# Layer 1: input split for the next trip moved into the current trip, with bank waits across trips and a starting credit on the evacuation semaphores

A Trainium2 kernel in raw Bass, reviewed for correctness before it was run.

## The reference

~~~python
import numpy as np
import jax
import jax.numpy as jnp
def _softmax(x, axis=-1):
    return jax.nn.softmax(x, axis=axis)
def _gelu(x):
    return jax.nn.gelu(x, approximate=True)
def _silu(x):
    return jax.nn.silu(x)
def _sigmoid(x):
    return jax.nn.sigmoid(x)
def _layernorm(x, axis=-1, eps=1e-05):
    m = jnp.mean(x, axis=axis, keepdims=True)
    v = jnp.var(x, axis=axis, keepdims=True)
    return (x - m) / jnp.sqrt(v + eps)
def _scatter_add(tgt, idx, src, axis=0):
    return tgt.at[idx].add(src)
def _segment_sum(src, seg, n):
    return jax.ops.segment_sum(src, seg, n)
kernel_name = 'mk_adj_resnorm_d4_adj_r2_2de0ff'
def setup_inputs(seed: int=0):
    np.random.seed(seed)
    _w = jnp.asarray
    def _rec_inputs():
        import jax
        import jax.numpy as jnp
        _gk = jax.random.key(seed)
        x = -0.0002928 + 1 * jax.random.normal(jax.random.fold_in(_gk, 1), (8, 1024, 128), jnp.float32)
        _a = jax.random.bernoulli(jax.random.fold_in(_gk, 2), 0.0078125, (1024, 1024))
        _af = _a.astype(jnp.float32)
        adj = _af
        return (x, adj)
    x, adj = _rec_inputs()
    def _L0_gnn_setup():
        import jax, jax.numpy as jnp
        import numpy as np
        B, N, C, D = (8, 1024, 128, 128)
        NEG = -1e+16
        key = jax.random.key(seed)
        k1, k2, k3, k4, k5 = jax.random.split(key, 5)
        inputs = jax.random.normal(k1, (B, N, C), dtype=jnp.float32)
        graph = jax.random.bernoulli(k2, 0.5, (N, N)).astype(jnp.float32)
        W = jax.random.normal(k3, (C, D), dtype=jnp.float32) * (1.0 / np.sqrt(C))
        b_lin = jax.random.normal(k4, (D,), dtype=jnp.float32) * 0.02
        b = jax.random.normal(k5, (D,), dtype=jnp.float32)
        return {'inputs': inputs, 'graph': graph, 'W': W, 'b_lin': b_lin, 'b': b}
    _L0_gnn_all = _L0_gnn_setup()
    _L0_gnn_in = {k: v for k, v in _L0_gnn_all.items() if k in ('W', 'b_lin', 'b')}
    del _L0_gnn_all
    def _L1_gnn_setup():
        import jax, jax.numpy as jnp
        import numpy as np
        N = 2048
        NFEAT, NHID, NCLASS = (128, 256, 128)
        B = 4
        def _slconv(x, adj, S, W):
            support = jnp.einsum('bnf,fh->bnh', x, W)
            weighting = adj * S
            return jnp.einsum('nm,bmh->bnh', weighting, support)
        key = jax.random.key(seed)
        ks = jax.random.split(key, 6)
        x = jax.random.normal(ks[0], (B, N, NFEAT), dtype=jnp.float32)
        adj = jax.random.uniform(ks[1], (N, N), dtype=jnp.float32)
        S = jnp.ones((N, N), dtype=jnp.float32)
        W1 = jax.random.normal(ks[2], (NFEAT, NHID), dtype=jnp.float32) / np.sqrt(NFEAT)
        W2 = jax.random.normal(ks[3], (NHID, 2 * NHID), dtype=jnp.float32) / np.sqrt(NHID)
        W3 = jax.random.normal(ks[4], (2 * NHID, NCLASS), dtype=jnp.float32) / np.sqrt(2 * NHID)
        return {'x': x, 'adj': adj, 'S': S, 'W1': W1, 'W2': W2, 'W3': W3}
    _L1_gnn_all = _L1_gnn_setup()
    _L1_gnn_in = {k: v for k, v in _L1_gnn_all.items() if k in ('W1', 'W2', 'W3')}
    del _L1_gnn_all
    def _L2_gnn_setup():
        import jax, jax.numpy as jnp
        import numpy as np
        EPS = 1e-05
        def _batchnorm(x, gamma, beta):
            mu = jnp.mean(x, axis=0)
            var = jnp.var(x, axis=0)
            return (x - mu) * jax.lax.rsqrt(var + EPS) * gamma + beta
        key = jax.random.key(seed)
        ks = jax.random.split(key, 4)
        b, n, d, h, o = (32, 1024, 128, 256, 128)
        features = jax.random.normal(ks[0], (b, n, d), dtype=jnp.float32)
        A = jax.random.uniform(ks[1], (n, n), dtype=jnp.float32)
        lim1 = float(np.sqrt(6.0 / (d + h)))
        W1 = jax.random.uniform(ks[2], (h, d), minval=-lim1, maxval=lim1, dtype=jnp.float32)
        b1 = jnp.zeros((h,), jnp.float32)
        lim2 = float(np.sqrt(6.0 / (h + o)))
        W2 = jax.random.uniform(ks[3], (o, h), minval=-lim2, maxval=lim2, dtype=jnp.float32)
        b2 = jnp.zeros((o,), jnp.float32)
        g1 = jnp.ones((h,), jnp.float32)
        be1 = jnp.zeros((h,), jnp.float32)
        g2 = jnp.ones((o,), jnp.float32)
        be2 = jnp.zeros((o,), jnp.float32)
        return {'features': features, 'A': A, 'W1': W1, 'b1': b1, 'g1': g1, 'be1': be1, 'W2': W2, 'b2': b2, 'g2': g2, 'be2': be2}
    _L2_gnn_all = _L2_gnn_setup()
    _L2_gnn_in = {k: v for k, v in _L2_gnn_all.items() if k in ('W1', 'b1', 'g1', 'be1', 'W2', 'b2', 'g2', 'be2')}
    del _L2_gnn_all
    def _L3_gnn_setup():
        import jax, jax.numpy as jnp
        import numpy as np
        B, N, IN_DIM, OUT_DIM, H = (2, 2048, 128, 128, 4)
        HEAD_DIM = OUT_DIM // H
        EDGE_P = 0.01
        key = jax.random.key(seed)
        k1, k2, k3 = jax.random.split(key, 3)
        h = jax.random.normal(k1, (B, N, IN_DIM), dtype=jnp.float32)
        W = jax.random.normal(k2, (IN_DIM, 3 * OUT_DIM), dtype=jnp.float32) / np.sqrt(IN_DIM)
        adj = (jax.random.uniform(k3, (N, N)) < EDGE_P).astype(jnp.float32)
        adj = jnp.maximum(adj, jnp.eye(N, dtype=jnp.float32))
        return {'h': h, 'W': W, 'adj': adj}
    _L3_gnn_all = _L3_gnn_setup()
    _L3_gnn_in = {k: v for k, v in _L3_gnn_all.items() if k in ('W',)}
    del _L3_gnn_all
    return {'x': x, 'adj': adj, 'L0_gnn_W': _L0_gnn_in['W'], 'L0_gnn_b_lin': _L0_gnn_in['b_lin'], 'L0_gnn_b': _L0_gnn_in['b'], 'L1_gnn_W1': _L1_gnn_in['W1'], 'L1_gnn_W2': _L1_gnn_in['W2'], 'L1_gnn_W3': _L1_gnn_in['W3'], 'L2_gnn_W1': _L2_gnn_in['W1'], 'L2_gnn_b1': _L2_gnn_in['b1'], 'L2_gnn_g1': _L2_gnn_in['g1'], 'L2_gnn_be1': _L2_gnn_in['be1'], 'L2_gnn_W2': _L2_gnn_in['W2'], 'L2_gnn_b2': _L2_gnn_in['b2'], 'L2_gnn_g2': _L2_gnn_in['g2'], 'L2_gnn_be2': _L2_gnn_in['be2'], 'L3_gnn_W': _L3_gnn_in['W']}
def reference(x, adj, L0_gnn_W, L0_gnn_b_lin, L0_gnn_b, L1_gnn_W1, L1_gnn_W2, L1_gnn_W3, L2_gnn_W1, L2_gnn_b1, L2_gnn_g1, L2_gnn_be1, L2_gnn_W2, L2_gnn_b2, L2_gnn_g2, L2_gnn_be2, L3_gnn_W):
    import jax
    import jax.numpy as jnp
    def _L0_gnn_ref(inputs, graph, W, b_lin, b):
        import jax, jax.numpy as jnp
        import numpy as np
        B, N, C, D = (8, 1024, 128, 128)
        NEG = -1e+16
        h = jnp.einsum('bnc,cd->bnd', inputs, W) + b_lin
        scores = jnp.einsum('bnd,bmd->bnm', h, h) * graph[None, :, :]
        scores = jnp.where(scores == 0.0, NEG, scores)
        attention = jax.nn.softmax(scores, axis=2)
        return jnp.einsum('bnm,bmd->bnd', attention, h) + b
    def _L1_gnn_ref(x, adj, S, W1, W2, W3):
        import jax, jax.numpy as jnp
        import numpy as np
        N = 2048
        NFEAT, NHID, NCLASS = (128, 256, 128)
        B = 4
        def _slconv(x, adj, S, W):
            support = jnp.einsum('bnf,fh->bnh', x, W)
            weighting = adj * S
            return jnp.einsum('nm,bmh->bnh', weighting, support)
        h = jax.nn.relu(_slconv(x, adj, S, W1))
        h = jax.nn.relu(_slconv(h, adj, S, W2))
        return _slconv(h, adj, S, W3)
    def _L2_gnn_ref(features, A, W1, b1, g1, be1, W2, b2, g2, be2):
        import jax, jax.numpy as jnp
        import numpy as np
        EPS = 1e-05
        def _batchnorm(x, gamma, beta):
            mu = jnp.mean(x, axis=0)
            var = jnp.var(x, axis=0)
            return (x - mu) * jax.lax.rsqrt(var + EPS) * gamma + beta
        b, n, d = features.shape
        A_norm = A + jnp.eye(n, dtype=A.dtype)
        deg = jnp.sum(A_norm, axis=0) + jnp.sum(A_norm, axis=1) - jnp.diagonal(A_norm)
        dinv = jax.lax.rsqrt(deg)
        A_hat = A_norm * dinv[:, None] * dinv[None, :]
        agg = jnp.einsum('nm,bmd->bnd', A_hat, features)
        x = agg.reshape(-1, d)
        h = jax.nn.relu(_batchnorm(x @ W1.T + b1, g1, be1))
        out = h @ W2.T + b2
        out = _batchnorm(out, g2, be2)
        return out.reshape(b, n, -1)
    def _L3_gnn_ref(h, W, adj):
        import jax, jax.numpy as jnp
        import numpy as np
        B, N, IN_DIM, OUT_DIM, H = (2, 2048, 128, 128, 4)
        HEAD_DIM = OUT_DIM // H
        EDGE_P = 0.01
        Bn, Nn, _ = h.shape
        qkv = h @ W
        qkv = qkv.reshape(Bn, Nn, 3, H, HEAD_DIM).transpose(2, 0, 3, 1, 4)
        q, k, v = (qkv[0], qkv[1], qkv[2])
        mask = jnp.where(adj == 0, -jnp.inf, 0.0)
        scores = jnp.einsum('bhid,bhjd->bhij', q, k) / np.sqrt(HEAD_DIM) + mask
        attn = jax.nn.softmax(scores, axis=-1)
        out = jnp.einsum('bhij,bhjd->bhid', attn, v)
        return out.transpose(0, 2, 1, 3).reshape(Bn, Nn, OUT_DIM)
    x = _layernorm(x + _L0_gnn_ref(x, adj, L0_gnn_W, L0_gnn_b_lin, L0_gnn_b), axis=-1)
    x = _layernorm(x + _L1_gnn_ref(x, adj, adj, L1_gnn_W1, L1_gnn_W2, L1_gnn_W3), axis=-1)
    x = _layernorm(x + _L2_gnn_ref(x, adj, L2_gnn_W1, L2_gnn_b1, L2_gnn_g1, L2_gnn_be1, L2_gnn_W2, L2_gnn_b2, L2_gnn_g2, L2_gnn_be2), axis=-1)
    x = _layernorm(x + _L3_gnn_ref(x, L3_gnn_W, adj), axis=-1)
    return x
_drawn_inputs = setup_inputs
def setup_inputs(seed=0):
    import zlib
    import numpy as np
    out = dict(_drawn_inputs(seed))
    spreads = {'L2_gnn_b1': (0.0, 0.1),
     'L2_gnn_g1': (1.0, 0.2),
     'L2_gnn_be1': (0.0, 0.1),
     'L2_gnn_b2': (0.0, 0.1),
     'L2_gnn_g2': (1.0, 0.2),
     'L2_gnn_be2': (0.0, 0.1)}
    factors = {}
    for name, (base, spread) in spreads.items():
        noise = np.random.default_rng([zlib.crc32(name.encode()), seed]).standard_normal(out[name].shape)
        drawn = base * np.exp(spread * noise) if base else spread * noise
        out[name] = jnp.asarray(drawn.astype(out[name].dtype))
    for name, factor in factors.items():
        out[name] = (out[name] * factor).astype(out[name].dtype)
    return out
~~~

## The kernel before

This version passed the check below.

Parts that the change does not touch are left out, as marked.

~~~python
from contextlib import ExitStack
import concourse.bass as bass
import concourse.mybir as mybir
F32 = mybir.dt.float32
F32R = mybir.dt.float32r
BF16 = mybir.dt.bfloat16
ALU = mybir.AluOpType
ACT = mybir.ActivationFunctionType
AX = mybir.AxisListType
P = 128
NB = 8
N = 1024
NT = N // P
C = 128
BANK = 512
HALVES = N // BANK
BC = NT * C
NEG = -1e16
NO_EDGE = -1e30
EPS = 1e-5
def as_f32(ap):
    return ap.bitcast(F32)
class Mem:
    def __init__(self, nc, ctx, tag):
        self.nc, self.ctx, self.tag = nc, ctx, tag
    def sb(self, name, shape, dt=F32):
        return self.ctx.enter_context(self.nc.sbuf_tensor(f"{self.tag}_{name}", shape, dt))
    def ps(self, name, shape, dt=F32):
        return self.ctx.enter_context(self.nc.psum_tensor(f"{self.tag}_{name}", shape, dt))
    def sem(self, name):
        return self.ctx.enter_context(self.nc.semaphore(f"{self.tag}_{name}"))
class Keep:
    pass
def setup(nc, x, adj, keep):
    with ExitStack() as ctx:
# ... lines 36 to 46 left out
        def _(sp):
            for t in range(NT):
                sp.dma_start(a_f[:, t, :], adj[t * P:(t + 1) * P, :]).then_inc(adj_in[t], 16)
            for b in range(NB):
                sp.dma_start(keep.x_all[:, b * BC:(b + 1) * BC].rearrange("p (t c) -> p t c", c=C),
                             x[b].rearrange("(t p) c -> p t c", p=P)).then_inc(x_in, 16)
            sp.wait_ge(x_in, 16 * NB)
        @block.gpsimd
        def _(pool):
# ... lines 56 to 83 left out
class RowNorm:
# ... lines 85 to 110 left out
    def pool(self, nc, pool, y, out, n, slot):
# ... lines 112 to 114 left out
        nc.gpsimd.tensor_tensor(self.ve[:, slot, :], var, self.consts[:, 0, :], ALU.add).then_inc(self.pool_own, 1)
        nc.gpsimd.tensor_tensor(y, y, mean[:, :, None].broadcast_to(shape), ALU.subtract).then_inc(self.pool_own, 1)
        pool.wait_ge(self.pool_own, 2 + 3 * n + 2)
        nc.gpsimd.tensor_tensor(self.rstd[:, slot, :], self.ve[:, slot, :], self.consts[:, 1, :], ALU.pow).then_inc(self.pool_own, 1)
# ... lines 119 to 121 left out
def walk(eng, steps, lead, tail, step):
    def where(b, par, first, last):
# ... lines 124 to 129 left out
        return at
    def graph(b, par, first=False, last=False):
        for st in range(steps):
            step(where(b, par, first, last), st)
# ... lines 134 to 142 left out
def layer0(nc, W, b_lin, b_out, keep):
    PAIRS = NT // 2
    PW = 2 * P
    PREP = 6
    STEPS = NT
    with ExitStack() as ctx:
# ... lines 149 to 174 left out
        CREDIT = {"t_done": 2, "et_ps1": 4, "et_done0": 1, "et_done1": 1, "v_ps": 2, "o_ps": 2, "y_done": 1, "x_left": 1}
        w_in = s["w_in"]
        block = ctx.enter_context(nc.Block())
        def done(eng, name, count):
            eng.wait_ge(s[name], count + CREDIT.get(name, 0))
        def free(eng, name, use):
            eng.wait_ge(s[name], use + 1)
# ... lines 182 to 252 left out
        def _(act):
            def prepare(b, par, j):
# ... lines 255 to 257 left out
                if kind == 0:
                    nc.scalar.copy(xT[:, part], pX[:]).then_inc(s["x_left"], 1)
                elif kind == 1:
                    nc.scalar.activation(hT[:, part], pX[:], ACT.Identity, bias=bl[:]).then_inc(s["hT_done"], 1)
                    act.wait_ge(s["hT_done"], b * HALVES + n + 1)
                    nc.scalar.copy(hT_hi[par][:, part], hT[:, part]).then_inc(s["hi_done"], 1)
                else:
                    nc.scalar.copy(h_n[par][:, 4 * n:4 * n + 4, :].rearrange("p t c -> p (t c)"), pX[:]).then_inc(s["x_left"], 1)
# ... lines 266 to 294 left out
        def _(pool):
# ... lines 296 to 300 left out
            def take_x(b, par, first):
                if not first:
                    pool.wait_ge(s["x_ps"], (b - 1) * PREP + 2)
                    pool.wait_ge(s["xb_done"], b)
                nc.gpsimd.tensor_copy(xc[:], keep.x_all[:, bass.ds(b * BC, BC)]).then_inc(s["x_cur"], 1)
                pool.wait_ge(s["x_cur"], b + 1)
                if not first:
# ... lines 308 to 320 left out
        def _(dve):
# ... lines 322 to 342 left out
            def finish(b, par, ib):
                two = slice(2 * ib, 2 * ib + 2)
                nc.vector.reciprocal(rinv[:, two], rsum[:, two]).then_inc(s["rinv_done"], 1)
                dve.wait_ge(s["rinv_done"], b * PAIRS + ib + 1)
# ... lines 347 to 357 left out
            def step(at, st):
# ... lines 359 to 362 left out
                if ahead := at(st + 3):
                    no_edge(*ahead)
                if (behind := at(st - 2)) and behind[2] % 2 == 1:
                    finish(behind[0], behind[1], behind[2] // 2)
                if 0 <= st < PREP and (later := at(st + STEPS)):
                    prepare(later[0], later[1], st)
            for j in range(PREP):
                prepare(0, 0, j)
            walk(dve, STEPS, 3, 3, step)
class Order:
    def __init__(self, jobs):
        self.jobs = jobs
        self.index = {j: n for n, (j, _) in enumerate(jobs)}
        self.trip = {"p": len(jobs), "a": sum("a" in e for _, e in jobs), "d": sum("d" in e for _, e in jobs)}
    def bank(self, job):
        return self.index[job] % 8
    def count(self, who, job):
        n = self.index[job] + 1
        return n if who == "p" else sum(who in e for _, e in self.jobs[:n])
    def before(self, job, back=8):
        n = self.index[job] - back
        return self.jobs[n] if n >= 0 else None
def split_weights(nc, dve, pairs, sem):
    for n, (w, hi, lo) in enumerate(pairs):
        nc.vector.tensor_copy(hi, w).then_inc(sem, 1)
        dve.wait_ge(sem, 2 * n + 1)
        nc.vector.tensor_tensor(lo, w, as_f32(hi), ALU.subtract).then_inc(sem, 1)
def layer1(nc, W1, W2, W3, keep):
    H1, H2 = W1.shape[1], W2.shape[1]
    B1, B2 = H1 // P, H2 // P
    G = 2
    jobs = []
    for g in range(G):
        jobs += [(("y1", g, n), "ad") for n in range(HALVES)]
    for g in range(G):
        jobs += [(("h1", g, n), "ad") for n in range(NT // 2)]
    for g in range(G):
        jobs += [(("y2", g, c, n), "ad") for n in range(HALVES) for c in range(B1)]
    def h2_jobs(g, n):
        return [(("h2", g, n, q), "a" if q % 2 == 0 else "d") for q in range(B2)]
    def s3_job(g, n):
        return [(("s3", g, n), "ad")]
    jobs += h2_jobs(0, 0) + h2_jobs(1, 0) + s3_job(0, 0) + h2_jobs(0, 1) + s3_job(1, 0) + h2_jobs(1, 1)
    jobs += s3_job(0, 1) + s3_job(1, 1)
    for g in range(G):
        jobs += [(("z", g, n), "a") for n in range(HALVES)]
    for g in range(G):
        jobs += [(("o", g, n), "d") for n in range(HALVES)]
    order = Order(jobs)
    ap, dp, pp = order.trip["a"], order.trip["d"], order.trip["p"]
    with ExitStack() as ctx:
        m = Mem(nc, ctx, "l1")
        w1_f, w2_f = m.sb("w1_f", [P, H1]), m.sb("w2_f", [P, B1 * H2])
        w1_hi, w1_lo = m.sb("w1_hi", [P, H1], F32R), m.sb("w1_lo", [P, H1], F32R)
        w2_hi, w2_lo = m.sb("w2_hi", [P, B1 * H2], F32R), m.sb("w2_lo", [P, B1 * H2], F32R)
        w3 = m.sb("w3", [P, B2, C])
        n_hi, n_lo = ([m.sb(f"n_{k}{g}", [P, NT * H1], F32R) for g in range(G)] for k in ("hi", "lo"))
        f_hi, f_lo = ([m.sb(f"f_{k}{g}", [P, B1 * N], F32R) for g in range(G)] for k in ("hi", "lo"))
        h2t = [m.sb(f"h2t{g}", [P, B2, BANK]) for g in range(G)]
        zt = m.sb("zt", [P, G, HALVES, BANK])
        y = m.sb("y", [P, 2, NT // 2, C])
        norm = RowNorm(m, NT // 2)
        ps = [m.ps(f"ps{k}", [P, BANK]) for k in range(8)]
        s = {n: m.sem(n) for n in ("w_in", "w_split", "x_hi", "x_lo", "filled", "act_out", "dve_out")}
        filled, act_out, dve_out = s["filled"], s["act_out"], s["dve_out"]
        block = ctx.enter_context(nc.Block())
        def bank(job):
            return ps[order.bank(job)]
        @block.sync
        def _(sp):
            sp.dma_start(w1_f[:], W1).then_inc(s["w_in"], 16)
            sp.dma_start(w2_f[:].rearrange("p (k h) -> p k h", h=H2), W2.rearrange("(k p) h -> p k h", p=P)).then_inc(s["w_in"], 16)
            sp.dma_start(w3[:], W3.rearrange("(k p) h -> p k h", p=P)).then_inc(s["w_in"], 16)
        @block.tensor
        def _(pe):
            pe.wait_ge(s["w_split"], 4)
            with pe.Fori(0, NB // G) as r:
                def emptied(job):
                    by = dict(order.jobs)[job]
                    if "d" in by:
                        pe.wait_ge(dve_out, r * dp + order.count("d", job))
                    else:
                        pe.wait_ge(act_out, r * ap + order.count("a", job))
                def free(job):
                    before = order.before(job)
                    if before:
                        emptied(before[0])
                def over_nodes(job, g, col, n):
                    free(job)
                    width = H1 if job[0] == "y2" else C
                    for t in range(NT):
                        at = t * width + col
                        for k, v in enumerate((n_hi[g], n_lo[g])):
                            last = nc.tensor.matmul(bank(job)[:], v[:, at:at + P], keep.a2t[:, t, n * BANK:(n + 1) * BANK],
                                                    start=t == 0 and k == 0, stop=t == NT - 1 and k == 1)
                    last.then_inc(filled, 1)
                def h2(g, n):
                    for q in range(B2):
                        job = ("h2", g, n, q)
                        free(job)
                        for c in range(B1):
                            for k, (w, f) in enumerate(((w2_hi, f_hi), (w2_hi, f_lo), (w2_lo, f_hi))):
                                last = nc.tensor.matmul(bank(job)[:], w[:, c * H2 + q * P:c * H2 + (q + 1) * P],
                                                        f[g][:, c * N + n * BANK:c * N + (n + 1) * BANK],
                                                        start=c == 0 and k == 0, stop=c == B1 - 1 and k == 2)
                        last.then_inc(filled, 1)
                def s3(g, n):
                    job = ("s3", g, n)
                    free(job)
                    emptied(("h2", g, n, B2 - 2))
                    emptied(("h2", g, n, B2 - 1))
                    for t in range(4):
                        for q in range(B2):
                            last = nc.tensor.matmul(bank(job)[:, t * P:(t + 1) * P], h2t[g][:, q, t * P:(t + 1) * P], w3[:, q, :],
                                                    start=q == 0, stop=q == B2 - 1)
                    last.then_inc(filled, 1)
                for g in range(G):
                    pe.wait_ge(s["x_lo"], r * G + g + 1)
                    for n in range(HALVES):
                        over_nodes(("y1", g, n), g, 0, n)
                for g in range(G):
                    for n in range(NT // 2):
                        job = ("h1", g, n)
                        free(job)
                        emptied(("y1", g, n // 2))
                        for t in (2 * n, 2 * n + 1):
                            for k, (f, w) in enumerate(((f_hi, w1_hi), (f_hi, w1_lo), (f_lo, w1_hi))):
                                last = nc.tensor.matmul(bank(job)[:, (t % 2) * H1:(t % 2 + 1) * H1], f[g][:, t * P:(t + 1) * P], w[:],
                                                        start=k == 0, stop=k == 2)
                        last.then_inc(filled, 1)
                for g in range(G):
                    emptied(("h1", g, NT // 2 - 1))
                    for n in range(HALVES):
                        for c in range(B1):
                            over_nodes(("y2", g, c, n), g, c * P, n)
                emptied(("y2", 0, B1 - 1, HALVES - 1))
                h2(0, 0)
                emptied(("y2", 1, B1 - 1, HALVES - 1))
                h2(1, 0)
                s3(0, 0)
                h2(0, 1)
                s3(1, 0)
                h2(1, 1)
                s3(0, 1)
                s3(1, 1)
                for g in range(G):
                    emptied(("s3", g, HALVES - 1))
                    for n in range(HALVES):
                        over_nodes(("z", g, n), g, 0, n)
                for g in range(G):
                    for n in range(HALVES):
                        job = ("o", g, n)
                        free(job)
                        emptied(("z", g, n))
                        for t in range(4):
                            last = nc.tensor.transpose(bank(job)[:, t * P:(t + 1) * P], zt[:, g, n, t * P:(t + 1) * P], keep.ident[:])
                        last.then_inc(filled, 1)
        @block.scalar
        def _(act):
            with act.Fori(0, NB // G) as r:
                def out(dst, job, func=ACT.Copy):
                    act.wait_ge(filled, r * pp + order.count("p", job))
                    nc.scalar.activation(dst, bank(job)[:], func).then_inc(act_out, 1)
                for job, by in order.jobs:
                    if "a" not in by:
                        continue
                    kind, g, n = job[0], job[1], job[-1]
                    if kind == "y1":
                        out(f_hi[g][:, n * BANK:(n + 1) * BANK], job)
                    elif kind == "h1":
                        out(n_hi[g][:, n * BANK:(n + 1) * BANK], job, ACT.Relu)
                    elif kind == "y2":
                        at = job[2] * N + n * BANK
                        out(f_hi[g][:, at:at + BANK], job)
                    elif kind == "h2":
                        out(h2t[g][:, n, :], job, ACT.Relu)
                    elif kind == "s3":
                        out(n_hi[g][:, n * BANK:(n + 1) * BANK], job)
                    elif kind == "z":
                        out(zt[:, g, n, :], job)
        @block.gpsimd
        def _(pool):
            norm.pool_init(nc, pool)
            with pool.Fori(0, NB // G) as r:
                for g in range(G):
                    for n in range(HALVES):
                        x_half = keep.x_all[:, bass.ds((r * G + g) * BC + n * BANK, BANK)].rearrange("p (t c) -> p t c", c=C)
                        norm.pool(nc, pool, y[:, n], x_half, (r * G + g) * HALVES + n, n)
        @block.vector
        def _(dve):
            dve.wait_ge(s["w_in"], 48)
            split_weights(nc, dve, ((w1_f[:], w1_hi[:], w1_lo[:]), (w2_f[:], w2_hi[:], w2_lo[:])), s["w_split"])
            with dve.Fori(0, NB // G) as r:
                def low(dst, hi, job):
                    dve.wait_ge(act_out, r * ap + order.count("a", job))
                    nc.vector.tensor_tensor(dst, bank(job)[:], as_f32(hi), ALU.subtract).then_inc(dve_out, 1)
                def low_relu(dst, hi, job):
                    dve.wait_ge(act_out, r * ap + order.count("a", job))
                    nc.vector.scalar_tensor_tensor(out=dst, in0=bank(job)[:], scalar=0.0, in1=as_f32(hi),
                                                   op0=ALU.max, op1=ALU.subtract).then_inc(dve_out, 1)
                for g in range(G):
                    x_g = keep.x_all[:, bass.ds((r * G + g) * BC, BC)]
                    nc.vector.tensor_copy(n_hi[g][:, 0:BC], x_g).then_inc(s["x_hi"], 1)
                    dve.wait_ge(s["x_hi"], r * G + g + 1)
                    nc.vector.tensor_tensor(n_lo[g][:, 0:BC], x_g, as_f32(n_hi[g][:, 0:BC]), ALU.subtract).then_inc(s["x_lo"], 1)
                for job, by in order.jobs:
                    if "d" not in by:
                        continue
                    kind, g, n = job[0], job[1], job[-1]
                    part = slice(n * BANK, (n + 1) * BANK)
                    if kind == "y1":
                        low(f_lo[g][:, part], f_hi[g][:, part], job)
                    elif kind == "h1":
                        low_relu(n_lo[g][:, part], n_hi[g][:, part], job)
                    elif kind == "y2":
                        at = job[2] * N + n * BANK
                        low(f_lo[g][:, at:at + BANK], f_hi[g][:, at:at + BANK], job)
                    elif kind == "h2":
                        dve.wait_ge(filled, r * pp + order.count("p", job))
                        nc.vector.tensor_scalar(h2t[g][:, n, :], bank(job)[:], 0.0, None, ALU.max).then_inc(dve_out, 1)
                    elif kind == "s3":
                        low(n_lo[g][:, part], n_hi[g][:, part], job)
                    elif kind == "o":
                        x_half = keep.x_all[:, bass.ds((r * G + g) * BC + n * BANK, BANK)]
                        dve.wait_ge(filled, r * pp + order.count("p", job))
                        group = (r * G + g) * HALVES + n
                        norm.wait_slot(dve, group)
                        nc.vector.tensor_tensor(y[:, n].rearrange("p t c -> p (t c)"), bank(job)[:], x_half, ALU.add).then_inc(dve_out, 1)
                        dve.wait_ge(dve_out, r * dp + order.count("d", job))
                        norm.vector(nc, dve, y[:, n], group, n)
def layer2_graph(nc, W1, W2, keep, l2):
    with ExitStack() as ctx:
        m = Mem(nc, ctx, "l2g")
        H = W1.shape[0]
        KH = H // P
        w1, w2 = m.sb("w1", [P, KH, C]), m.sb("w2", [P, H])
        wt_f = m.sb("wt_f", [P, 2 * H])
        ones = m.sb("ones", [P, P])
        expo = m.sb("expo", [P, NT])
        rows, cols, diag, deg = (m.sb(n, [P, NT]) for n in ("rows", "cols", "diag", "deg"))
        dpart = m.sb("dpart", [P, NT])
        scratch = m.sb("scratch", [P, 2, P])
        spread = m.sb("spread", [P, NT, P])
        pt = m.ps("pt", [P, 4, N], BF16)
        pw = m.ps("pw", [P, 2 * H])
        pd = m.ps("pd", [P, HALVES, BANK])
        s = {n: m.sem(n) for n in ("w_in", "init", "tr_done", "ev_done", "diag_done", "rows_done", "cols_done", "dd_done",
                                   "own", "deg_done", "dinv_done", "spread_done", "pd_done", "w_ps", "wt_done", "w_split", "bc_done")}
        block = ctx.enter_context(nc.Block())
        @block.sync
        def _(sp):
            sp.dma_start(w1[:], W1.rearrange("(k p) d -> p k d", p=P)).then_inc(s["w_in"], 16)
            sp.dma_start(w2[:], W2).then_inc(s["w_in"], 16)
        @block.gpsimd
        def _(pool):
            nc.gpsimd.memset(ones[:], 1.0).then_inc(s["init"], 1)
            nc.gpsimd.memset(expo[:], -0.5).then_inc(s["init"], 1)
            pool.wait_ge(s["init"], 2)
            pool.wait_ge(s["deg_done"], 1)
            nc.gpsimd.tensor_tensor(l2.dinv[:], deg[:], expo[:], ALU.pow).then_inc(s["dinv_done"], 1)
        @block.tensor
        def _(pe):
            for mt in range(NT):
                if mt >= 4:
                    pe.wait_ge(s["ev_done"], mt - 3)
                for t in range(NT):
                    last = nc.tensor.transpose(pt[:, mt % 4, t * P:(t + 1) * P], keep.neg_a[:, t, mt * P:(mt + 1) * P], keep.ident_b[:])
                last.then_inc(s["tr_done"], 1)
            pe.wait_ge(s["w_in"], 32)
            for k in range(KH):
                nc.tensor.transpose(pw[:, k * P:(k + 1) * P], w1[:, k, :], keep.ident[:])
            for k in range(KH):
                last = nc.tensor.transpose(pw[:, H + k * P:H + (k + 1) * P], w2[:, k * P:(k + 1) * P], keep.ident[:])
            last.then_inc(s["w_ps"], 1)
            pe.wait_ge(s["init"], 2)
            pe.wait_ge(s["spread_done"], NT)
            for t in range(NT):
                last = nc.tensor.matmul(pd[:, t // 4, (t % 4) * P:(t % 4 + 1) * P], ones[:], spread[:, t, :], start=True, stop=True)
            last.then_inc(s["pd_done"], 1)
        @block.scalar
# ... lines 643 to 651 left out
        def _(dve):
            nc.vector.tensor_reduce(rows[:], keep.neg_a[:], axis=AX.X, op=ALU.add).then_inc(s["rows_done"], 1)
            for mt in range(NT):
                dve.wait_ge(s["ev_done"], mt + 1)
                d = keep.a2t[:, mt, mt * P:(mt + 1) * P]
                nc.vector.tensor_tensor(d, as_f32(d), keep.ident[:], ALU.add).then_inc(s["diag_done"], 1)
            dve.wait_ge(s["diag_done"], NT)
            nc.vector.tensor_reduce(cols[:], as_f32(keep.a2t[:]), axis=AX.X, op=ALU.add).then_inc(s["cols_done"], 1)
            for mt in range(NT):
                if mt >= 2:
                    dve.wait_ge(s["dd_done"], mt - 1)
                nc.vector.tensor_tensor_reduce(out=scratch[:, mt % 2, :], in0=as_f32(keep.a2t[:, mt, mt * P:(mt + 1) * P]), in1=keep.ident[:],
                                               scale=1.0, scalar=0.0, op0=ALU.mult, op1=ALU.add,
                                               accum_out=diag[:, mt:mt + 1]).then_inc(s["dd_done"], 1)
# ... lines 666 to 669 left out
            dve.wait_ge(s["own"], 1)
            nc.vector.scalar_tensor_tensor(out=deg[:], in0=dpart[:], scalar=1.0, in1=diag[:], op0=ALU.add, op1=ALU.subtract).then_inc(s["deg_done"], 1)
            dve.wait_ge(s["dinv_done"], 1)
            for t in range(NT):
# ... lines 674 to 676 left out
def layer2_hidden(nc, b1, keep, l2):
    G, KH = 2, 2
    jobs = []
    for g in range(G):
        jobs += [(("agg", g, n), "ad") for n in range(HALVES)]
    for g in range(G):
        jobs += [(("hid", g, k, n), "a") for n in range(HALVES) for k in range(KH)]
    order = Order(jobs + [(("pad", k), "") for k in range(-len(jobs) % 8)])
    ap, dp, pp = order.trip["a"], order.trip["d"], len(jobs)
    with ExitStack() as ctx:
        m = Mem(nc, ctx, "l2h")
        b_s = m.sb("b_s", [P, KH])
        xs = [m.sb(f"xs{g}", [P, NT, C]) for g in range(G)]
        x_hi, x_lo, a_hi, a_lo = ([m.sb(f"{n}{g}", [P, N], F32R) for g in range(G)] for n in ("x_hi", "x_lo", "a_hi", "a_lo"))
        agg = [m.sb(f"agg{g}", [P, N]) for g in range(G)]
        ps = [m.ps(f"ps{k}", [P, BANK]) for k in range(8)]
# ... lines 693 to 702 left out
        def _(pe):
            with pe.Fori(0, NB // G) as r:
                def emptied(job):
                    if "d" in dict(order.jobs)[job]:
                        pe.wait_ge(dve_out, r * dp + order.count("d", job))
                    else:
                        pe.wait_ge(act_out, r * ap + order.count("a", job))
                for g in range(G):
                    pe.wait_ge(s["x_lo"], r * G + g + 1)
                    for n in range(HALVES):
                        job = ("agg", g, n)
# ... lines 714 to 730 left out
        def _(act):
            act.wait_ge(s["b_in"], 16 * KH)
            with act.Fori(0, NB // G) as r:
                for job, by in jobs:
                    g, n = job[1], job[-1]
                    part = slice(n * BANK, (n + 1) * BANK)
                    if job[0] == "agg":
                        act.wait_ge(s["agg_done"], r * dp + order.count("d", job))
                        nc.scalar.copy(a_hi[g][:, part], agg[g][:, part]).then_inc(act_out, 1)
                    else:
                        act.wait_ge(filled, r * pp + order.count("p", job))
                        act.sem_inc(s["passed"], 1)
                        nc.scalar.activation(l2.hT[:, job[2], bass.ds((r * G + g) * N + n * BANK, BANK)], bank(job)[:],
                                             ACT.Identity, bias=b_s[:, job[2]:job[2] + 1]).then_inc(act_out, 1)
        @block.vector
        def _(dve):
            with dve.Fori(0, NB // G) as r:
                for g in range(G):
                    x_g = keep.x_all[:, bass.ds((r * G + g) * BC, BC)].rearrange("p (t c) -> p t c", c=C)
                    nc.vector.tensor_tensor(xs[g][:], x_g, l2.dinv[:, :, None].broadcast_to([P, NT, C]), ALU.mult).then_inc(s["xs_done"], 1)
                    dve.wait_ge(s["xs_done"], r * G + g + 1)
                    xs_g = xs[g][:].rearrange("p t c -> p (t c)")
                    nc.vector.tensor_copy(x_hi[g][:], xs_g).then_inc(s["x_hi"], 1)
                    dve.wait_ge(s["x_hi"], r * G + g + 1)
                    nc.vector.tensor_tensor(x_lo[g][:], xs_g, as_f32(x_hi[g][:]), ALU.subtract).then_inc(s["x_lo"], 1)
                for job, by in jobs:
                    g, n = job[1], job[-1]
                    part = slice(n * BANK, (n + 1) * BANK)
                    if job[0] == "agg":
                        dve.wait_ge(filled, r * pp + order.count("p", job))
                        nc.vector.tensor_tensor(agg[g][:, part], bank(job)[:], l2.dinv_all[:, part], ALU.mult).then_inc(s["agg_done"], 1)
                        dve.wait_ge(act_out, r * ap + order.count("a", job))
                        nc.vector.tensor_tensor(a_lo[g][:, part], agg[g][:, part], as_f32(a_hi[g][:, part]), ALU.subtract).then_inc(dve_out, 1)
                    else:
                        k = job[2]
                        dve.wait_ge(act_out, r * ap + order.count("a", job))
                        nc.vector.bn_stats(l2.stats[:, k, bass.ds(((r * G + g) * HALVES + n) * 6, 6)],
                                           l2.hT[:, k, bass.ds((r * G + g) * N + n * BANK, BANK)]).then_inc(s["stats"], 1)
def batch_norm_terms(nc, dve, stats, g, be, t, sems, k, done):
    own, var_ready, rstd_ready = sems
# ... lines 771 to 777 left out
    dve.wait_ge(own, 3 * k + 3)
    nc.vector.tensor_tensor(t["shift"][:, k:k + 1], be, t["mean_s"][:, k:k + 1], ALU.subtract).then_inc(done, 1)
def norm_tiles(m, count):
    t = {n: m.sb(f"bn_{n}", [P, count]) for n in ("ve", "rstd", "scale", "mean_s", "shift", "expo")}
    t["mv"] = m.sb("bn_mv", [P, count, 2])
    return t
def layer2_output(nc, g1, be1, b2, g2, be2, keep, l2):
    KH, H = 2, 2 * P
    with ExitStack() as ctx:
# ... lines 787 to 869 left out
        def _(dve):
# ... lines 871 to 874 left out
            with dve.Fori(0, NB // 2) as r:
                b = 2 * r
                for g in range(2):
                    dve.wait_ge(s["r_done"], (b + g + 1) * KH)
                    nc.vector.tensor_copy(r_hi[:, g], r_f[:, g]).then_inc(s["r_hi"], 1)
                    dve.wait_ge(s["r_hi"], b + g + 1)
                    nc.vector.tensor_tensor(r_lo[:, g], r_f[:, g], as_f32(r_hi[:, g]), ALU.subtract).then_inc(s["r_lo"], 1)
                for g in range(2):
                    dve.wait_ge(s["o_done"], b + g + 1)
                    for n in range(HALVES):
                        nc.vector.bn_stats(stats2[:, bass.ds(((b + g) * HALVES + n) * 6, 6)],
                                           oT[:, bass.ds((b + g) * N + n * BANK, BANK)]).then_inc(s["stats"], 1)
            dve.wait_ge(s["stats"], NB * HALVES)
            batch_norm_terms(nc, dve, stats2[:], gb2[:, 1:2], gb2[:, 2:3], t2, (s["own2"], s["var2"], s["rstd2"]), 0, s["bn2"])
            with dve.Fori(0, NB // 2) as r:
                b = 2 * r
                for g in range(2):
                    x_g = keep.x_all[:, bass.ds((b + g) * BC, BC)]
                    dve.wait_ge(s["z_ps"], b + g + 1)
                    norm.wait_slot(dve, b + g)
                    nc.vector.tensor_tensor(y[:, g].rearrange("p t c -> p (t c)"), flat(pz[g]), x_g, ALU.add).then_inc(s["y_done"], 1)
                    dve.wait_ge(s["y_done"], b + g + 1)
                    norm.vector(nc, dve, y[:, g], b + g, g)
def layer2(nc, W1, b1, g1, be1, W2, b2, g2, be2, keep):
    H = W1.shape[0]
# ... lines 900 to 910 left out
def layer3(nc, W, keep, out):
    NH, HD = 4, 32
    PAIRS = NT // 2
    STEPS = NT * NH
    PW = 2 * P
    SCALE = float(HD) ** -0.5
    X, K, V, Q = range(4)
    PREP = {9: (X, 0), 10: (X, 1), 11: (K, 0), 12: (K, 1), 17: (V, 0), 18: (V, 1), 19: (Q, 0), 20: (Q, 1)}
    ORDER = list(PREP.values())
    NP = len(ORDER)
    BOTH = range(1, STEPS, 4)
    ATTEND = {0: [0], 1: [1], 2: [2], 3: [3], 4: [4], 5: [5], 6: [6, 7]}
    LOADS = 16 * 4 * NH
    with ExitStack() as ctx:
# ... lines 925 to 947 left out
        CREDIT = {"l_done": 2, "et_ps1": 4, "et_done0": 1, "et_done1": 1, "v_ps": 2, "oT_done": 1, "o_ps": 2, "x_left": 1}
        block = ctx.enter_context(nc.Block())
        def done(eng, name, count):
            eng.wait_ge(s[name], count + CREDIT.get(name, 0))
        def free(eng, name, use):
            eng.wait_ge(s[name], use + 1)
        @block.sync
        def _(sp):
            sp.dma_start(w[:, 0:2 * C], W[:, 0:2 * C]).then_inc(s["out_done0"], 16)
            sp.dma_start(w[:, 2 * C:3 * C], W[:, 2 * C:3 * C]).then_inc(s["out_done1"], 16)
            def stack_k(b, par):
                done(sp, "x_left", b * NP + ORDER.index((K, 1)) + 1)
                for g in range(4):
                    for h in range(NH):
                        sp.dma_start(as_f32(k4[par][g * HD:(g + 1) * HD, h, :]),
                                     as_f32((hi_s, lo_s)[g % 2][h * HD:(h + 1) * HD, :])).then_inc(s["k_in"], 16)
            def stack_q(b, half):
                part = slice(half * BANK, (half + 1) * BANK)
                for g in range(4):
                    for h in range(NH):
                        sp.dma_start(as_f32(q4[g * HD:(g + 1) * HD, h, part]),
                                     as_f32((hi_s, lo_s)[g // 2][h * HD:(h + 1) * HD, part])).then_inc(s[f"q_in{half}"], 16)
            def store(b, v):
                norm.wait_done(sp, b * PAIRS + v)
# ... lines 972 to 992 left out
            for k in range(2):
                sp.wait_ge(s[f"out_done{k}"], 16 * (NB * PAIRS // 2 + 1))
        @block.gpsimd
        def _(pool):
# ... lines 997 to 1000 left out
            def take_x(b, par, first):
                if not first:
                    pool.wait_ge(s["v_ps"], (b - 1) * PAIRS + CREDIT["v_ps"])
                nc.gpsimd.tensor_copy(v_n[par][:].rearrange("p t c -> p (t c)"), keep.x_all[:, bass.ds(b * BC, BC)]).then_inc(s["x_cur"], 1)
            def step(at, st):
                if st == 8 and (later := at(STEPS)):
# ... lines 1007 to 1092 left out
        def _(act):
            def prepare(b, par, kind, n):
# ... lines 1095 to 1098 left out
                if (kind, n) == (Q, 0):
                    act.wait_ge(s["k_in"], LOADS * (b + 1))
                act.wait_ge(s["x_ps"], b * NP + ORDER.index((kind, n)) + 1)
                if kind == X:
                    nc.scalar.copy(xT[:, part], pX[:]).then_inc(s["x_left"], 1)
                elif kind == V:
                    nc.scalar.copy(v_n[par][:, 4 * n:4 * n + 4, :].rearrange("p t c -> p (t c)"), pX[:]).then_inc(s["x_left"], 1)
                else:
                    nc.scalar.activation(hi_s[:, part], pX[:], ACT.Copy, scale=-SCALE if kind == Q else 1.0).then_inc(s["hi_done"], 1)
            def exponential(b, par, st):
                act.wait_ge(s["l_done"], b * STEPS + st + 1 + CREDIT["l_done"])
# ... lines 1110 to 1139 left out
        def _(dve):
            def prepare(b, par, kind, n):
                if kind in (K, Q):
                    part = slice(n * BANK, (n + 1) * BANK)
                    dve.wait_ge(s["hi_done"], b * 4 + 2 * (kind == Q) + n + 1)
                    nc.vector.scalar_tensor_tensor(out=lo_s[:, part], in0=pX[:], scalar=-SCALE if kind == Q else 1.0,
                                                   in1=as_f32(hi_s[:, part]), op0=ALU.mult, op1=ALU.subtract).then_inc(s["x_left"], 1)
            nc.vector.tensor_scalar(keep.neg_a[:], keep.neg_a[:], 0.0, -NO_EDGE, ALU.is_equal, ALU.mult).then_inc(s["penalty"], 1)
            dve.wait_ge(s["penalty"], 1)
# ... lines 1149 to 1171 left out
            def finish(b, par, v):
# ... lines 1173 to 1182 left out
                for i2 in range(2):
                    nc.vector.tensor_tensor(y[:, slot, i2, :].rearrange("p (h d) -> p h d", d=HD),
                                            pX[:, i2 * P:(i2 + 1) * P].rearrange("p (h d) -> p h d", d=HD),
                                            rinv[:, slot, i2, :, None].broadcast_to([P, NH, HD]), ALU.mult)\
                        .then_inc(s["turned_left" if i2 else "scaled"], 1)
                dve.wait_ge(s["turned_left"], n + 1)
                y_two = y[:, slot].rearrange("p t c -> p (t c)")
                nc.vector.tensor_tensor(y_two, y_two, keep.x_all[:, bass.ds(b * BC + v * PW, PW)], ALU.add).then_inc(s["y_done"], 1)
                dve.wait_ge(s["y_done"], n + 1)
                norm.vector(nc, dve, y[:, slot], n, slot)
# ... lines 1193 to 1220 left out
_INS = ["x", "adj", "L0_gnn_W", "L0_gnn_b_lin", "L0_gnn_b", "L1_gnn_W1", "L1_gnn_W2", "L1_gnn_W3", "L2_gnn_W1", "L2_gnn_b1",
        "L2_gnn_g1", "L2_gnn_be1", "L2_gnn_W2", "L2_gnn_b2", "L2_gnn_g2", "L2_gnn_be2", "L3_gnn_W"]
def kernel(**inputs):
# ... lines 1224 to 1228 left out
    for name in _INS:
        a = np.ascontiguousarray(inputs[name])
        arrays[f"in_{name}"] = a
        args.append(nc.dram_tensor(f"in_{name}", a.shape, mybir.dt.from_np(a.dtype), kind="ExternalInput").ap())
    args.append(nc.dram_tensor("out_x", (NB, N, C), F32, kind="ExternalOutput").ap())
# ... lines 1234 to 1236 left out
~~~

## The change

The change lets TensorE begin the next pair of batches in layer 1 without waiting for VectorE to finish the current pair. VectorE splits the next trip's `x` into the unused upper half of `n_hi`/`n_lo` just before `("s3", 0, 1)`; a prologue covers trip 0, and the last trip is peeled. `x_lo` then no longer implies that the PSUM banks are free, so the first eight jobs of a trip wait for the last eight of the trip before. GpSimd credits `act_out` and `dve_out` with one whole trip, so these waits also hold on trip 0.

~~~diff
--- before.py
+++ after.py
@@ -436,18 +436,19 @@
         @block.tensor
         def _(pe):
             pe.wait_ge(s["w_split"], 4)
             with pe.Fori(0, NB // G) as r:
-                def emptied(job):
-                    by = dict(order.jobs)[job]
-                    if "d" in by:
-                        pe.wait_ge(dve_out, r * dp + order.count("d", job))
+                def emptied(job, trips=1):
+                    if "d" in dict(order.jobs)[job]:
+                        pe.wait_ge(dve_out, (r + trips) * dp + order.count("d", job))
                     else:
-                        pe.wait_ge(act_out, r * ap + order.count("a", job))
+                        pe.wait_ge(act_out, (r + trips) * ap + order.count("a", job))
                 def free(job):
                     before = order.before(job)
                     if before:
                         emptied(before[0])
+                    else:
+                        emptied(jobs[order.index[job] - 8][0], trips=0)
                 def over_nodes(job, g, col, n):
                     free(job)
                     width = H1 if job[0] == "y2" else C
                     for t in range(NT):
@@ -478,9 +479,9 @@
                     last.then_inc(filled, 1)
                 for g in range(G):
                     pe.wait_ge(s["x_lo"], r * G + g + 1)
                     for n in range(HALVES):
-                        over_nodes(("y1", g, n), g, 0, n)
+                        over_nodes(("y1", g, n), g, BC, n)
                 for g in range(G):
                     for n in range(NT // 2):
                         job = ("h1", g, n)
                         free(job)
@@ -541,8 +542,11 @@
                     elif kind == "z":
                         out(zt[:, g, n, :], job)
         @block.gpsimd
         def _(pool):
+            for name, trip in (("act_out", ap), ("dve_out", dp)):
+                for _ in range(trip):
+                    pool.sem_inc(s[name], 1)
             norm.pool_init(nc, pool)
             with pool.Fori(0, NB // G) as r:
                 for g in range(G):
                     for n in range(HALVES):
@@ -551,22 +555,25 @@
         @block.vector
         def _(dve):
             dve.wait_ge(s["w_in"], 48)
             split_weights(nc, dve, ((w1_f[:], w1_hi[:], w1_lo[:]), (w2_f[:], w2_hi[:], w2_lo[:])), s["w_split"])
-            with dve.Fori(0, NB // G) as r:
+            def split_x(b, g):
+                x_g, part = keep.x_all[:, bass.ds(b * BC, BC)], slice(BC, 2 * BC)
+                nc.vector.tensor_copy(n_hi[g][:, part], x_g).then_inc(s["x_hi"], 1)
+                dve.wait_ge(s["x_hi"], b + 1)
+                nc.vector.tensor_tensor(n_lo[g][:, part], x_g, as_f32(n_hi[g][:, part]), ALU.subtract).then_inc(s["x_lo"], 1)
+            def trip(r, last):
                 def low(dst, hi, job):
-                    dve.wait_ge(act_out, r * ap + order.count("a", job))
+                    dve.wait_ge(act_out, (r + 1) * ap + order.count("a", job))
                     nc.vector.tensor_tensor(dst, bank(job)[:], as_f32(hi), ALU.subtract).then_inc(dve_out, 1)
                 def low_relu(dst, hi, job):
-                    dve.wait_ge(act_out, r * ap + order.count("a", job))
+                    dve.wait_ge(act_out, (r + 1) * ap + order.count("a", job))
                     nc.vector.scalar_tensor_tensor(out=dst, in0=bank(job)[:], scalar=0.0, in1=as_f32(hi),
                                                    op0=ALU.max, op1=ALU.subtract).then_inc(dve_out, 1)
-                for g in range(G):
-                    x_g = keep.x_all[:, bass.ds((r * G + g) * BC, BC)]
-                    nc.vector.tensor_copy(n_hi[g][:, 0:BC], x_g).then_inc(s["x_hi"], 1)
-                    dve.wait_ge(s["x_hi"], r * G + g + 1)
-                    nc.vector.tensor_tensor(n_lo[g][:, 0:BC], x_g, as_f32(n_hi[g][:, 0:BC]), ALU.subtract).then_inc(s["x_lo"], 1)
                 for job, by in order.jobs:
+                    if job == ("s3", 0, 1) and not last:
+                        for g in range(G):
+                            split_x((r + 1) * G + g, g)
                     if "d" not in by:
                         continue
                     kind, g, n = job[0], job[1], job[-1]
                     part = slice(n * BANK, (n + 1) * BANK)
@@ -587,10 +594,15 @@
                         dve.wait_ge(filled, r * pp + order.count("p", job))
                         group = (r * G + g) * HALVES + n
                         norm.wait_slot(dve, group)
                         nc.vector.tensor_tensor(y[:, n].rearrange("p t c -> p (t c)"), bank(job)[:], x_half, ALU.add).then_inc(dve_out, 1)
-                        dve.wait_ge(dve_out, r * dp + order.count("d", job))
+                        dve.wait_ge(dve_out, (r + 1) * dp + order.count("d", job))
                         norm.vector(nc, dve, y[:, n], group, n)
+            for g in range(G):
+                split_x(g, g)
+            with dve.Fori(0, NB // G - 1) as r:
+                trip(r, False)
+            trip(NB // G - 1, True)
 def layer2_graph(nc, W1, W2, keep, l2):
     with ExitStack() as ctx:
         m = Mem(nc, ctx, "l2g")
         H = W1.shape[0]
~~~

## The check

The check is the build for the chip, then a run in the instruction-level simulator with its race detector on. The run must end, and the outputs must be finite and agree with the reference within bounds. The ways it can end:

A. it passes
B. a data race: two accesses to the same memory (SBUF, PSUM or DRAM) that nothing orders, a PSUM bank conflict among them
C. a semaphore race: a wait that different increments can meet, or an increment or clear that is not ordered with a wait and can change what the wait sees
D. deadlock or hang: instructions wait on each other for ever, whether the build finds the cycle, the simulator stops, or the run times out
E. NaN or inf turns up in an output or on the way
F. wrong values: finite, but they differ from the reference by more than the check allows
G. a read of memory that was never written or still holds another tile's data, or an access out of bounds
H. the build refuses the kernel: no space, an operand or instruction that the hardware rules do not allow, or a check of the builder such as low-precision accumulation
I. the chip stops the program with an error

## The review, before the run

**Job table.** The jobs are y1 0–3, h1 4–11, y2 12–19, h2/s3 20–39, z 40–43 and o 44–47. That makes pp = 48 and ap = dp = 36. 48 is a multiple of 8, so `jobs[order.index[job] - 8]` names the job that last used the same bank. y1 follows z on banks 0–3, and h1(0, 0..3) follows o on banks 4–7.

**Bank reuse across trips: safe.** For y1(0,0) on trip r, PE waits for `act_out >= 36r + 33`. After z(0,0) of trip r-1 the value is 36 + 36(r-1) + 33, which is the same number. The `dve_out` wait for o gives the same sum. Every other wait on these two semaphores moved to `(r + 1)` or `(r + trips)`, including VectorE's own wait before `norm.vector`.

**Upper half of `n_hi`/`n_lo`: safe.**
- The tiles are 2048 wide. `over_nodes(..., BC, n)` reads columns 1024–2047, s3 writes only 0–1023, and z reads only 0–1023.
- The last earlier readers are the y2 matmuls. Before the split VectorE has waited on `filled` for h2(1,1,3), job 37, which PE finishes after y2.
- The next writer is h1 with n = 2, 3. ACT and VectorE reach it through `filled` of a job that PE runs after y1.

**`x_hi`/`x_lo`: safe.** The prologue brings each to 2. Trip r adds batches 2(r+1) and 2(r+1)+1. The peeled trip adds none, so the total is 8. PE's `r * G + g + 1` matches, and the split waits only on its own `x_hi`.

**`keep.x_all`: safe.** The split reads batches of trip r+1, while GpSimd rewrites batches of trip r or earlier.

**`f_hi`, `f_lo`, `zt`, `h2t`: safe.** Each new write follows a `filled` count that PE reaches after its old reads.

**Deadlock, numerics, rules.** The credit loop waits on nothing, so the first waits (33 to 36) are always met. Arithmetic and dtypes are unchanged, and no uninitialised half is read.

**Least trusted: the credits.** `pool.sem_inc(s[name], 1)` runs on GpSimd, while ACT and VectorE increment the same two semaphores. Nothing in the shown code orders the streams before partial values are waited on. GpSimd signals nobody else in layer 1 until the norm.

- `act_out`: PE's first wait is 33. Once it passes, PE fills y1(0,0) and ACT may increment while credits 34–36 are outstanding. PE's next wait, 34, can be met by credit 34 or by ACT's first evacuation.
- `dve_out`: VectorE's four y1 increments depend on `act_out` and never on the `dve_out` credits. The first wait on `dve_out` is PE's 33 for h1(0,0). It can be met by 33 credits, or by 29 credits and four VectorE increments.

The data stays safe. There are only 36 credits, so a value of 36 + k proves k real evacuations, and trip 0 has no earlier bank use. In practice the credits probably land during the weight DMA. The values should therefore be right.

A detector that asks whether unordered increments can meet one wait has a case here, whatever the timing. The `CREDIT` tables of layers 0 and 3 look similar. If GpSimd issues those credits before its first `x_cur`, that signal orders them ahead of everything else. The lines that would show it are left out, and layer 1 has no such signal. Elsewhere the kernel keeps unordered incrementers apart (`adj_in[t]`, `q_in{half}`, `act_out` against `dve_out`) or waits for the full total (`w_in` at 48).

The open question is whether the detector credits the counting argument or demands ordered increments. The ambiguity fits a semaphore race literally, so that is slightly more likely than a pass.

Chances: A 0.42, B 0.04, C 0.46, D 0.03, E 0.01, F 0.02, G 0.01, H 0.01, I 0.00.

Forecast: C.

## The result

The version failed with a semaphore race.

~~~text
SemaphoreRace: Activation (I-3449) increments semaphore 155:l1_act_out from 36 to 37 and is not ordered after PE (I-2816)'s wait for it >= 34, which can be met by Pool (I-3627) (incremented it to 34) and also by this update: on hardware the wait may pass after either.
~~~

## The repair

A later version passed the same check. Against the failing version:

~~~diff
--- before.py
+++ after.py
@@ -430,18 +430,20 @@
             return ps[order.bank(job)]
         @block.sync
         def _(sp):
             sp.dma_start(w1_f[:], W1).then_inc(s["w_in"], 16)
             sp.dma_start(w2_f[:].rearrange("p (k h) -> p k h", h=H2), W2.rearrange("(k p) h -> p k h", p=P)).then_inc(s["w_in"], 16)
             sp.dma_start(w3[:], W3.rearrange("(k p) h -> p k h", p=P)).then_inc(s["w_in"], 16)
         @block.tensor
         def _(pe):
             pe.wait_ge(s["w_split"], 4)
+            pe.wait_ge(act_out, ap)
+            pe.wait_ge(dve_out, dp)
             with pe.Fori(0, NB // G) as r:
                 def emptied(job, trips=1):
                     if "d" in dict(order.jobs)[job]:
                         pe.wait_ge(dve_out, (r + trips) * dp + order.count("d", job))
                     else:
                         pe.wait_ge(act_out, (r + trips) * ap + order.count("a", job))
                 def free(job):
                     before = order.before(job)
                     if before:
~~~

## Why

**The fault.** The change gives `act_out` two incrementing engines with no order between them. GpSimd adds one trip of credits with `pool.sem_inc(s[name], 1)`, 36 times for `act_out` and then 36 times for `dve_out`. ACT adds one per evacuation with `.then_inc(act_out, 1)`. TensorE starts waiting for partial sums before all the credits are known to have arrived.

**The wait in the message.** With ap = 36, the z jobs hold counts 33 to 36. `emptied(jobs[order.index[job] - 8][0], trips=0)` therefore makes the four y1 jobs of trip 0 wait for `act_out` at 33, 34, 35 and 36. PE's `act_out` waits with `trips=1` start at 57 (for h2(0,0,0)), and trip 1's y1 waits start at 69. So `>= 34` can only be the wait before y1(0,1) on trip 0.

**The order of events.**
1. PE passes `>= 33` and issues the y1(0,0) matmuls. The last one increments `filled`.
2. ACT's `act.wait_ge(filled, r * pp + order.count("p", job))` passes. ACT evacuates y1(0,0) and increments `act_out`.
3. PE, next in its own stream, waits for `>= 34`.

Steps 2 and 3 both follow step 1, and neither waits for the other. With 33 credits landed, the value 34 can come from Pool's next credit or from ACT's evacuation. That is the tool's "can be met by Pool (I-3627) (incremented it to 34) and also by this update".

ACT's second evacuation needs y1(0,1), which comes after this wait. I-3449 is therefore ACT's first evacuation, and "from 36 to 37" shows that all 36 credits had landed before it in the simulated run. The detector objects to the missing order, not to an interleaving that happened.

The same shape exists on `dve_out`. The wait before h1(0,0) is `>= 33`, which 33 credits can meet, or 29 credits and VectorE's four y1 increments. VectorE's own wait for `act_out >= 37` could also be completed by a late credit. The message reports neither.

**The repair.** These two lines stand before the loop:

`pe.wait_ge(act_out, ap)`
`pe.wait_ge(dve_out, dp)`

At that point PE has filled no bank of layer 1. ACT's increments need `filled`. VectorE's need `filled`, or an `act_out` value of at least 37, which 36 credits alone cannot reach. Only Pool can therefore have raised either semaphore, and 36 proves that every credit is in. All ACT and VectorE increments then follow through `filled`, so the later waits have one possible set of increments.

This is a real order and not a silenced check. It cannot hang, because GpSimd's credit loop waits on nothing. `act_out` and `dve_out` still have two incrementing engines each in the version that passed, so sharing alone was not the fault.

**What needed no change.** `split_x`, the `BC` offset, the peeled last trip, the `(r + 1)` counts and the `else` branch of `free`, which issues the wait in the message, are unchanged in the repair, and that version passed.

**Not settled.** Whether the `act_out` wait alone would pass was not run. GpSimd issues the `dve_out` credits after the `act_out` ones, so the first wait says nothing about them. The time the two waits cost was not measured.

## On a chip

Wrong data is unlikely: only 36 credits exist, so a value of 36 + k still proves k real evacuations in order, and on trip 0 no bank has an earlier use within layer 1. The tool says the wait may pass after either update on hardware, but here either one is harmless. This rests on counting in the code; no chip run is shown.

## The review in hindsight

The review forecast C and named the instruction pair. The deciding step was "PE's next wait, 34, can be met by credit 34 or by ACT's first evacuation." It came from asking which engines increment `act_out` and what orders them, and from putting numbers on the first trip. The tool message matches it. The value 36 before ACT's update is consistent with "In practice the credits probably land during the weight DMA", though it shows only that the credits had landed before ACT's first evacuation in the simulated run.

The review kept two questions apart: whether the data is safe, and whether the increments are ordered. The first has a counting argument; the second does not, and the check tests the second as well.

One small gap is real. On the credits it looked only at PE's waits. VectorE's `dve.wait_ge(act_out, (r + 1) * ap + order.count("a", job))` has the same ambiguity on its first job.

## What to carry to other kernels

When a change seeds a semaphore with credits from one engine while another engine increments it, go through every wait that is not known to come after the last credit and ask whether the second engine can have incremented by then. Here PE's first such wait, 33, was harmless and its second, 34, was refused. A counting argument may keep the data safe and the check can still refuse the wait. Check that the full credit of each semaphore is waited for, or that a later signal of the crediting engine is, before anything can trigger another engine's increment of it. The Trainium skill, "DMA: Bandwidth & Descriptors", describes the harmful relative: two DMAs in flight on one semaphore, where one's early increments let the wait for the other pass too soon.
